# A change to a kernel

A Trainium2 kernel in raw Bass for eight cores. Each change is traced through the code before it is run; then its result is given, and at the end why.

## The inputs

From the reference program:

~~~python
kernel_name = 'mk_adaln_ffn_d2_seqx_r4_e9cbd0'
~~~

The reference program's inputs, by name, type and shape, before any split over the cores:

~~~text
x: float32 [64, 64, 1024]
cond_128: float32 [64, 128]
fside_S_0: float32 [64]
L0_cond_W0: float32 [128, 128]
L0_cond_b0: float32 [128]
L0_cond_W1: float32 [128, 128]
L0_cond_b1: float32 [128]
L0_cond_W2: float32 [128, 8]
L0_cond_b2: float32 [8]
L0_cond_weight: float32 [8, 64, 64, 1]
L0_cond_bias_k: float32 [8, 64]
L0_ffn_A: float32 [64, 16, 1024]
L0_ffn_B: float32 [64, 1024, 16]
L0_ffn_Wr: float32 [64, 1024]
L1_cond_weight: float32 [64, 16, 9]
L1_cond_c_weight: float32 [64, 128]
L1_ffn_qw: int32 [1024, 1024]
L1_ffn_sw: float32 []
L1_ffn_bias: float32 [1024]
~~~

## The kernel

This version passes the check below. Parts that the changes do not touch are left out, as marked.

~~~python
import numpy as np
import concourse.bass as bass
from concourse import mybir
from contextlib import ExitStack
NCORES = 8
def adaln_ffn_core(nc, x, xa, mlp, rowvec, mixk, wr, a1, an, b, q, conv_taps, sw, bias, out):
    f32, f32r, bf16, i32 = mybir.dt.float32, mybir.dt.float32r, mybir.dt.bfloat16, mybir.dt.int32
    ALU, ACT, AX = mybir.AluOpType, mybir.ActivationFunctionType, mybir.AxisListType
    P = 128
    T, _, L = x.shape
    NG, CG = 4, 16
    C = NG * CG
    BT = P // C
    NB = BT * T
    NK = rowvec.shape[1] // T - C // T
    ROWS = T * P
    E = HID = P
    LC = L // P
    KX = wr.shape[1] // LC
    JC = an.shape[0]
    R = JC * P // KX
    D = NO = L
    HALF = 512
    KH = JC // 2
    SCALING = 32.0 / R
    LOWEST = -3.4028234663852886e38
    PH = P // CG
    M = L // PH
    PAD = 4
    NQ = 2
    OG = C // NG
    assert M == P and PH * OG == P and BT == 2 and NB * C == ROWS == HALF and D == 2 * HALF and JC * P == 2 * HALF
    EMB, W0, B0, W1, B1, W2 = 0, NB, NB + HID, NB + HID + 1, NB + 2 * HID + 1, NB + 2 * HID + 2
    B2, FSIDE = 0, T * NK
    WK = 0
    CW = WK + C * NK
    OWN = CW + C
    DIAG = OWN + BT
    BIAS_K = DIAG + NK
    BIAS_OWN = BIAS_K + P
    MIXK = BIAS_OWN + NK
    with ExitStack() as ctx:
        base = -(-nc.sbuf_base // 64) * 64
        SIZE = {f32: 4, f32r: 4, i32: 4, bf16: 2}
        free = [base]
        def sb(name, shape, dt=f32, at=free):
            size = SIZE[dt]
            for n in shape[1:]:
                size *= n
            here = at[0]
            at[0] += -(-size // 32) * 32
            return nc.alloc_sbuf_tensor_at(name, shape, dt, offset=here)
# ... lines 53 to 55 left out
        NRAW = 4
# ... lines 57 to 79 left out
        NLATE = 3
        early_at = [b_hi_end - NLATE * D * 4]
# ... lines 82 to 115 left out
        bias_terms = sb("bias_terms", [P, T, P], f32, xb_at)
        bias_lo_at = [xb_at[0]]
        bias_lo = sb("bias_lo", [P, T, P], f32r, bias_lo_at)
        sc_t = sb("sc_t", [P, ROWS], f32, xb_at)
        agg_w = sb("agg_w", [P, T, P], f32, xb_at)
        prod = sb("prod", [P, 2, C, NK], f32, xb_at)
        assert xb_at[0] <= xb_end
        bias_hi = sb("bias_hi", [P, T, P], f32r, stage_at)
        ones_r = sb("ones_r", [P, P], f32r, stage_at)
        assert stage_at[0] <= stage_end
        mlp_sb = sb("mlp_sb", [P, NB + 2 * HID + 2 + NK], f32, early_at)
        mixk_sb = sb("mixk_sb", [P, MIXK], f32, early_at)
        rowvec_sb = sb("rowvec_sb", [1, T * NK + C], f32, early_at)
        h_mlp = sb("h_mlp", [HID, 2, NB], f32, early_at)
        h_own = sb("h_own", [HID, T, P], f32, early_at)
        ones = sb("ones", [P, P], f32, early_at)
        l_max = sb("l_max", [P, T], f32, early_at)
        l_sum = sb("l_sum", [P, T], f32, early_at)
        l_inv = sb("l_inv", [P, T], f32, early_at)
        l_exp = sb("l_exp", [P, T, NK], f32, early_at)
        att = sb("att", [P, T, NK], f32, early_at)
        att_diag = sb("att_diag", [P, T, NK], f32, early_at)
        att_own = sb("att_own", [P, T], f32, early_at)
        agg_sum = sb("agg_sum", [P, 2, C], f32, early_at)
        rsw = sb("rsw", [P, KX], f32, early_at)
        warm = sb("warm", [P, 1], f32, early_at)
        assert early_at[0] <= b_hi_end
        s_pre = sb("s_pre", [P, T, KX], f32, early2_at)
        s_all = sb("s_all", [P, T, KX], f32, early2_at)
        best = sb("best", [P, T, 2, 8], f32, early2_at)
        b_own_terms = sb("b_own_terms", [P, T, NK], f32, early2_at)
        b_own = sb("b_own", [P, T], f32, early2_at)
# ... lines 148 to 150 left out
        gates = sb("gates", [P, T, P // KX, KX], f32, early2_at)
        ctx_own = sb("ctx_own", [NB, C], f32, early2_at)
        filler = sb("filler", [P, HALF], bf16, early2_at)
        assert early2_at[0] <= b_lo_end
        s_cut = prod[:, 0, :, :].rearrange("p c k -> p (c k)")[:, 0:T * KX].rearrange("p (t k) -> p t k", k=KX)
        s_rest = prod[:, 1, :, :].rearrange("p c k -> p (c k)")[:, 0:T * KX].rearrange("p (t k) -> p t k", k=KX)
        s_exp = prod[:, 0, :, :].rearrange("p c k -> p (c k)")[:, T * KX:2 * T * KX].rearrange("p (t k) -> p t k", k=KX)
        ctx_rows = nc.dram_tensor("ctx_rows", [NB, C], f32, kind="Internal").ap()
        x1_phases = nc.dram_tensor("x1_phases", [T, PH, P, M], f32, kind="Internal").ap()
        ps = ctx.enter_context(nc.psum_tensor("ps", [P, 8, HALF], f32))
        P0 = (0, 1, 2, 3)
        SC_T, SMALL, AGG_B = 4, 5, 7
        MLP, LOGITS, CTX = 0, 2 * NB, 2 * NB + T * NK
        P1 = (6, 7, 0, 1)
        SC, RSW, G_T = 0, T * KX, 6
        MIX = ((2, 3, 4, 5), (6, 7, 0, 1), (6, 7, 0, 1), (6, 7, 0, 1))
        X1 = (2, 3)
        Z = (4, 6)
        Y = (0, 1)
        def sem(name):
            return ctx.enter_context(nc.semaphore(name))
        mlp_in, rowvec_in, mixk_in = sem("mlp_in"), sem("rowvec_in"), sem("mixk_in")
        x_in = [sem(f"x_in{t}") for t in range(T)]
        wr_in, taps_in, bias_in = sem("wr_in"), sem("taps_in"), sem("bias_in")
        raw_in = [sem(f"raw_in{i}") for i in range(len(slots))]
        zeroed, consts, filler_sb = sem("zeroed"), sem("consts"), sem("filler_sb")
        hid_ps, hid_sb, h_own_sb, logits_ps = sem("hid_ps"), sem("hid_sb"), sem("h_own_sb"), sem("logits_ps")
        soft, soft_exp, att_sb, att_own_sb = sem("soft"), sem("soft_exp"), sem("att_sb"), sem("att_own_sb")
        x_hi_sb, x_lo_sb = sem("x_hi_sb"), sem("x_lo_sb")
        a0_hi_sb, a1_hi_sb, a0_lo_sb, a1_lo_sb = sem("a0_hi_sb"), sem("a1_hi_sb"), sem("a0_lo_sb"), sem("a1_lo_sb")
        step_ps, p_ps, p_hi_sb, p_lo_sb = sem("step_ps"), sem("p_ps"), sem("p_hi_sb"), sem("p_lo_sb")
        mix_step, agg_w_sb, agg_hi_sb, agg_lo_sb = sem("mix_step"), sem("agg_w_sb"), sem("agg_hi_sb"), sem("agg_lo_sb")
        ones_r_sb, bias_hi_sb, bias_lo_sb = sem("ones_r_sb"), sem("bias_hi_sb"), sem("bias_lo_sb")
        bias_terms_sb, agg_b_ps, agg_b_sb = sem("bias_terms_sb"), sem("agg_b_ps"), sem("agg_b_sb")
        ctx_ps, ctx_sb, ctx_out, ctx_in = sem("ctx_ps"), sem("ctx_sb"), sem("ctx_out"), sem("ctx_in")
        b_own_step = sem("b_own_step")
        wr_hi_sb, wr_lo_sb, rsw_sb, rs_sb = sem("wr_hi_sb"), sem("wr_lo_sb"), sem("rsw_sb"), sem("rs_sb")
        sc_t_ps, sc_t_sb, s_pre_ps, s_pre_sb, sc_ps = (sem("sc_t_ps"), sem("sc_t_sb"), sem("s_pre_ps"), sem("s_pre_sb"),
                                                       sem("sc_ps"))
        gate_step, gate_exp, gates_sb, g_t_ps, g_t_sb = (sem("gate_step"), sem("gate_exp"), sem("gates_sb"),
# ... lines 191 to 202 left out
        LOADS = [(("xa", 0), 4), (("xa", 1), 5), (("xa", 2), 6), (("xa", 3), 7), (("xa", 4), 8), (("xa", 5), 9),
# ... lines 204 to 209 left out
        ORDER = [load for load, _ in LOADS]
        SLOT = dict(LOADS)
        SOURCE = {"xa": xa, "a1": a1, "an": an, "b": b, "q": q}
        def users(which, n):
            place = ORDER.index((which, n))
            return [load for load in ORDER[:place] if SLOT[load] == SLOT[which, n]]
        def raw_of(which, n):
            return slots[SLOT[which, n]]
        def raw_arrived(which, n):
            return raw_in[SLOT[which, n]], 16 * (len(users(which, n)) + 1)
        def upper(plane):
            return plane.bitcast(bf16).rearrange("p (n two) -> p n two", two=2)[:, :, 1]
        def a_lo_of(c):
            return a_lo[:, c, :]
        def a1_raw(c):
            return raw_of("a1", c // 2)[:, c % 2 * HALF:(c % 2 + 1) * HALF]
        def pair(t, half):
            at = MIX[t][2 * half]
            return ps[:, at:at + 2, :].rearrange("p k n -> p (k n)").rearrange("p (c u n) -> p c u n", u=2, n=P)
        block = ctx.enter_context(nc.Block())
        @block.sync
        def _(sp):
            def raw_free(which, n):
                if which == "xa":
                    sp.wait_ge(x_lo_sb, n + 1)
                    sp.wait_ge(a0_lo_sb, n + 1)
                elif which == "a1":
                    sp.wait_ge(a1_lo_sb, 2 * n + 2)
                elif which == "an":
                    sp.wait_ge(rs_sb, n + 1)
                elif which == "b":
                    sp.wait_ge(b_lo_sb, n + 1)
                else:
                    sp.wait_ge(q_sb, n + 1)
            def load(which, n):
                if users(which, n):
                    raw_free(*users(which, n)[-1])
                slot = SLOT[which, n]
                dst = slots[slot][:, :]
                sp.dma_start(dst.bitcast(i32) if which == "q" else dst, SOURCE[which][n, :, :]).then_inc(raw_in[slot], 16)
            sp.dma_start(mlp_sb[:, :], mlp).then_inc(mlp_in, 16)
            load("xa", 0)
            sp.dma_start(rowvec_sb[:, :], rowvec).then_inc(rowvec_in, 16)
            load("xa", 1)
            load("xa", 2)
            sp.dma_start(mixk_sb[:, :], mixk).then_inc(mixk_in, 16)
            load("xa", 3)
            load("xa", 4)
# ... lines 258 to 264 left out
            for n in range(3):
                load("b", n)
            sp.wait_ge(ctx_sb, 1)
            sp.dma_start(ctx_rows, ctx_own[:, :]).then_inc(ctx_out, 16)
            for n in range(4, JC):
                load("an", n)
# ... lines 271 to 284 left out
            sp.dma_start(taps_raw[:, :, :, :].rearrange("p q g n -> p (q g n)"), conv_taps).then_inc(taps_in, 16)
            sp.dma_start(sw_bc[:, :], sw.broadcast_to([P, 1])).then_inc(bias_in, 16)
            sp.dma_start(bias_bc[:, :], bias.broadcast_to([P, NO])).then_inc(bias_in, 16)
            sp.dma_start(ctx_bc[:, :], ctx_rows.rearrange("(one b) o -> one (b o)", one=1)
                         .broadcast_to([P, NB * C])).then_inc(ctx_in, 16)
            for n in range(LC):
                load("q", n)
            def to_runs(t):
                sp.wait_ge(x1_ph_sb, 2 * (t + 1))
                sp.dma_start(x1_phases[t].rearrange("h r m -> r h m"), x1_ph[:, :, :]).then_inc(x1_phases_in[t], 16)
                if t == 0:
                    sp.wait_ge(runs_zeroed, 2)
                else:
                    sp.wait_ge(runs_lo_sb, BT * t)
                sp.wait_ge(x1_phases_in[t], 16)
                for lo, m0 in ((0, 1), (PAD, 0)):
                    sp.dma_start(runs[lo * CG:(lo + PAD) * CG, :, m0:m0 + M],
                                 x1_phases[t, PAD - lo:2 * PAD - lo, :, :].rearrange("h (c a) m -> (h c) a m", c=CG)).then_inc(runs_in[t], 16)
            def store(t):
                for h in range(2):
                    sp.wait_ge(y_sb, 2 * t + h + 1)
                    hs = slice(h * HALF, (h + 1) * HALF)
                    sp.dma_start(out[t, :, hs], xb[:, t, hs]).then_inc(y_out, 16)
# ... lines 308 to 313 left out
        def _(pool):
            pool.memset(ident[:, :], 0.0).then_inc(zeroed, 1)
            pool.wait_ge(zeroed, 1)
            pool.affine_select(out=ident[:, :], in_=ident[:, :], compare_op=ALU.not_equal, fill=1.0,
                               base=0, pattern=[[-1, P]], channel_multiplier=1).then_inc(consts, 1)
            pool.memset(ones[:, :], 1.0).then_inc(consts, 1)
            def add_bias(t):
                pool.wait_ge(x1_sb, 2 * (t + 1))
                pool.tensor_tensor(xb[:, t, :], xb[:, t, :], bias_bc[:, :], ALU.add).then_inc(x1_bias, 1)
            pool.wait_ge(mixk_in, 16)
            pool.wait_ge(att_own_sb, 2)
            pool.tensor_tensor(bias_terms[:, :, :], mixk_sb[:, BIAS_K:BIAS_K + P].unsqueeze(1).broadcast_to([P, T, P]),
                               att_own[:, :].unsqueeze(2).broadcast_to([P, T, P]), ALU.mult).then_inc(bias_terms_sb, 1)
            pool.wait_ge(bias_in, 32)
            for t in range(T):
                add_bias(t)
        @block.scalar
        def _(act):
            act.wait_ge(consts, 1)
            act.activation(warm[:, :], ident[:, 0:1], ACT.Gelu)
            act.wait_ge(mlp_in, 16)
            for n, at in enumerate((B0, B1)):
                act.wait_ge(hid_ps, n + 1)
                act.activation(h_mlp[:, n, :], ps[:, SMALL, MLP + n * NB:MLP + (n + 1) * NB], ACT.Gelu,
                               bias=mlp_sb[:, at:at + 1]).then_inc(hid_sb, 1)
            def xa_lead(c):
                act.wait_ge(*raw_arrived("xa", c))
                act.activation(x_hi[:, c, :], raw_of("xa", c)[:, 0:ROWS], ACT.Copy).then_inc(x_hi_sb, 1)
                act.activation(a_hi[:, c, :], raw_of("xa", c)[:, ROWS:ROWS + HALF], ACT.Copy).then_inc(a0_hi_sb, 1)
            def a_lead(c):
                if c < LC - 1:
                    act.wait_ge(step_ps, c + 1)
                else:
                    act.wait_ge(p_ps, T)
                act.wait_ge(*raw_arrived("a1", c // 2))
                act.activation(a_hi[:, c, :], a1_raw(c), ACT.Copy).then_inc(a1_hi_sb, 1)
            def row_sum(n):
                act.wait_ge(*raw_arrived("an", n))
                act.activation(raw_of("an", n)[:, :], raw_of("an", n)[:, :], ACT.Copy,
                               accum_out=rs_t[:, n:n + 1]).then_inc(rs_sb, 1)
            def p_lead(half, t):
                act.wait_ge(p_ps, T * half + t + 1)
                act.activation(p_hi[:, t, half * HALF:(half + 1) * HALF], ps[:, (P0, P1)[half][t], :],
                               ACT.Copy).then_inc(p_hi_sb, 1)
            def agg_lead(t):
                act.wait_ge(agg_w_sb, t + 1)
                act.activation(agg_hl[:, t, 0, :], agg_w[:, t, :], ACT.Copy).then_inc(agg_hi_sb, 1)
            def b_lead(n):
                act.wait_ge(*raw_arrived("b", n))
                if n == 0:
                    act.wait_ge(a1_lo_sb, LC)
                elif n <= 4:
                    act.wait_ge(rs_sb, n)
                if n >= JC - NLATE:
                    act.wait_ge(sc_ps, 1)
                act.activation(b_hi[:, n, :], raw_of("b", n)[:, :], ACT.Copy).then_inc(b_hi_sb, 1)
            def q_float(n):
                act.wait_ge(*raw_arrived("q", n))
                act.activation(q_hi[:, n, :], raw_of("q", n)[:, :].bitcast(i32), ACT.Copy).then_inc(q_sb, 1)
            def hg_lead(t, half):
                act.wait_ge(hg_sb, 2 * t + half + 1)
                act.activation(hg_hi[:, half * KH:(half + 1) * KH, t * P:(t + 1) * P], stage[:, half, :, :],
                               ACT.Copy).then_inc(hg_hi_sb, 1)
            def runs_lead(t):
                act.wait_ge(runs_in[t], 32)
                if t >= 1:
                    act.wait_ge(conv_ps, BT * t)
                for bt in range(BT):
                    gs = slice(bt * NG, (bt + 1) * NG)
                    act.activation(runs_hi[:, gs, :], runs[:, gs, :], ACT.Copy).then_inc(runs_hi_sb, 1)
            def z_lead(t):
                act.wait_ge(z_sb, BT * (t + 1))
                if t >= 2:
                    act.wait_ge(y_ps, 2 * (t - 1))
                for h in range(2):
                    hs = slice(h * PH // 2, (h + 1) * PH // 2)
                    act.activation(z_hi[t % 2][:, hs, :], z[:, hs, :], ACT.Copy).then_inc(z_hi_sb, 1)
            act.activation(warm[:, :], ident[:, 0:1], ACT.Exp)
            xa_lead(0)
            xa_lead(1)
            xa_lead(2)
            xa_lead(3)
            act.wait_ge(soft, 2)
            act.activation(l_exp[:, :, :], l_exp[:, :, :], ACT.Exp).then_inc(soft_exp, 1)
            xa_lead(4)
            act.wait_ge(wr_in, 16)
            act.activation(wr_parts[:, :, 0:KX], wr_raw[:, :, :], ACT.Copy).then_inc(wr_hi_sb, 1)
            xa_lead(5)
            xa_lead(6)
            act.wait_ge(ctx_ps, 1)
            act.activation(ctx_own[:, :], ps[0:NB, SMALL, CTX:CTX + C], ACT.Copy).then_inc(ctx_sb, 1)
            xa_lead(7)
            act.wait_ge(consts, 2)
            act.activation(ones_r[:, :], ones[:, :], ACT.Copy).then_inc(ones_r_sb, 1)
            act.wait_ge(bias_terms_sb, 1)
            act.activation(bias_hi[:, :, :], bias_terms[:, :, :], ACT.Copy).then_inc(bias_hi_sb, 1)
            a_lead(0)
            a_lead(1)
            a_lead(2)
            agg_lead(0)
            a_lead(3)
            a_lead(4)
            agg_lead(1)
            act.wait_ge(agg_b_ps, 1)
            act.activation(agg_b[:, :, :].rearrange("p t n -> p (t n)"), ps[:, AGG_B, :], ACT.Copy).then_inc(agg_b_sb, 1)
            a_lead(5)
            row_sum(0)
# ... lines 421 to 425 left out
            act.wait_ge(sc_t_ps, 1)
            act.activation(sc_t[:, :], ps[:, SC_T, :], ACT.Copy).then_inc(sc_t_sb, 1)
            row_sum(3)
            a_lead(7)
# ... lines 430 to 436 left out
            act.wait_ge(gate_step, 2)
            act.activation(s_exp, s_exp, ACT.Exp).then_inc(gate_exp, 1)
            row_sum(7)
            b_lead(1)
# ... lines 441 to 446 left out
            act.wait_ge(g_t_ps, 1)
            act.activation(g_t[:, :], ps[:, G_T, :], ACT.Copy).then_inc(g_t_sb, 1)
            b_lead(6)
            hg_lead(0, 0)
# ... lines 451 to 456 left out
            act.wait_ge(taps_in, 16)
            act.activation(taps[:, :, :, 0, :], taps_raw[:, :, :, :], ACT.Copy).then_inc(taps_hi_sb, 1)
            act.wait_ge(p_ps, 2 * T)
            act.wait_ge(h_ps, 8)
# ... lines 461 to 471 left out
        def _(dve):
            dve.memset(filler[:, :], 1.0).then_inc(filler_sb, 1)
            def xa_rest(c):
                dve.wait_ge(x_hi_sb, c + 1)
                dve.tensor_tensor(x_lo[:, c, :], raw_of("xa", c)[:, 0:ROWS], x_hi[:, c, :].bitcast(f32),
                                  ALU.subtract).then_inc(x_lo_sb, 1)
                dve.wait_ge(a0_hi_sb, c + 1)
                dve.tensor_tensor(a_lo_of(c), raw_of("xa", c)[:, ROWS:ROWS + HALF], a_hi[:, c, :].bitcast(f32),
                                  ALU.subtract).then_inc(a0_lo_sb, 1)
            def a_rest(c):
                dve.wait_ge(a1_hi_sb, c + 1)
                dve.tensor_tensor(a_lo_of(c), a1_raw(c), a_hi[:, c, :].bitcast(f32), ALU.subtract).then_inc(a1_lo_sb, 1)
            def mix_terms(t):
                kernels = mixk_sb[:, WK:WK + C * NK].rearrange("p (o k) -> p o k", k=NK)
                dve.tensor_tensor(prod[:, t % 2, :, :], kernels, att[:, t, :].unsqueeze(1).broadcast_to([P, C, NK]),
                                  ALU.mult).then_inc(mix_step, 1)
            def mix_sum(t):
                dve.wait_ge(mix_step, 2 * t + 1)
                dve.tensor_reduce(agg_sum[:, t % 2, :], prod[:, t % 2, :, :], AX.X, ALU.add).then_inc(mix_step, 1)
                dve.wait_ge(mix_step, 2 * t + 2)
                dve.tensor_tensor(agg_w[:, t, :].rearrange("p (c b g) -> p c b g", b=BT, g=NG),
                                  agg_sum[:, t % 2, :].rearrange("p (c g) -> p c g", g=NG).unsqueeze(2).broadcast_to([P, CG, BT, NG]),
                                  mixk_sb[:, OWN:OWN + BT].unsqueeze(1).unsqueeze(3).broadcast_to([P, CG, BT, NG]),
                                  ALU.mult).then_inc(agg_w_sb, 1)
            def agg_rest(t):
                dve.wait_ge(agg_hi_sb, t + 1)
                dve.tensor_tensor(agg_hl[:, t, 1, :], agg_w[:, t, :], agg_hl[:, t, 0, :].bitcast(f32),
                                  ALU.subtract).then_inc(agg_lo_sb, 1)
            def p_rest(half, t):
                ks = slice(half * HALF, (half + 1) * HALF)
                dve.wait_ge(p_hi_sb, T * half + t + 1)
                dve.tensor_tensor(p_lo[:, t, ks], ps[:, (P0, P1)[half][t], :], p_hi[:, t, ks].bitcast(f32),
                                  ALU.subtract).then_inc(p_lo_sb, 1)
            def gated_sum(t):
                for half in range(2):
# ... lines 507 to 514 left out
                for half in range(2):
                    dve.wait_ge(h_lead, 2 * t + half + 1)
                    dve.tensor_tensor(stage[:, half, :, :], pair(t, half)[:, :, 1, :], stage[:, half, :, :],
                                      ALU.add).then_inc(h_sum, 1)
            def gated(t):
                ts = slice(t * P, (t + 1) * P)
                for half in range(2):
                    dve.wait_ge(h_sum, 2 * t + half + 1)
                    dve.tensor_tensor(stage[:, half, :, :], stage[:, half, :, :],
                                      g_t[:, ts].unsqueeze(1).broadcast_to([P, KH, P]), ALU.mult).then_inc(hg_sb, 1)
            def hg_rest(t):
                for half in range(2):
                    cs, ts = slice(half * KH, (half + 1) * KH), slice(t * P, (t + 1) * P)
                    dve.wait_ge(hg_hi_sb, 2 * t + half + 1)
                    dve.tensor_tensor(hg_lo[:, cs, ts], stage[:, half, :, :], hg_hi[:, cs, ts].bitcast(f32),
                                      ALU.subtract).then_inc(hg_lo_sb, 1)
            def b_rest(n):
                dve.wait_ge(b_hi_sb, n + 1)
                if n == JC - NLATE:
                    dve.wait_ge(g_t_ps, 1)
                dve.tensor_tensor(b_lo[:, n, :], raw_of("b", n)[:, :], b_hi[:, n, :].bitcast(f32),
                                  ALU.subtract).then_inc(b_lo_sb, 1)
            def x1_half(t, h):
                xs = xb[:, t, h * HALF:(h + 1) * HALF]
                dve.wait_ge(x1_ps, 2 * t + h + 1)
                dve.wait_ge(x_in[t], 16)
                if t >= 1 and h == 0:
                    dve.wait_ge(x1_phases_in[t - 1], 16)
                dve.scalar_tensor_tensor(out=x1_ph[:, :, h * HALF // PH:(h + 1) * HALF // PH].rearrange("p h m -> p m h"),
                                         in0=ps[:, X1[h], :].rearrange("p (m h) -> p m h", h=PH), scalar=SCALING,
                                         in1=xs.rearrange("p (m h) -> p m h", h=PH),
                                         op0=ALU.mult, op1=ALU.add).then_inc(x1_ph_sb, 1)
                dve.scalar_tensor_tensor(out=xs, in0=ps[:, X1[h], :], scalar=SCALING, in1=xs,
                                         op0=ALU.mult, op1=ALU.add).then_inc(x1_sb, 1)
            def runs_rest(t):
                for bt in range(BT):
                    gs = slice(bt * NG, (bt + 1) * NG)
                    dve.wait_ge(runs_hi_sb, BT * t + bt + 1)
                    dve.tensor_tensor(runs_lo[:, gs, :], runs[:, gs, :], runs_hi[:, gs, :].bitcast(f32),
                                      ALU.subtract).then_inc(runs_lo_sb, 1)
            def z_sum(t):
                for bt in range(BT):
# ... lines 557 to 563 left out
                    if t >= 1 and bt == 0:
                        dve.wait_ge(z_hi_sb, 2 * t)
                    dve.tensor_tensor(zs, parts[:, 0, :, :, :], add, ALU.add).then_inc(z_step, 1)
                    dve.wait_ge(z_step, n + 1)
                    dve.tensor_tensor(zs, parts[:, 1, :, :, :], zs, ALU.add).then_inc(z_sb, 1)
            def z_rest(t):
                for h in range(2):
                    hs = slice(h * PH // 2, (h + 1) * PH // 2)
                    dve.wait_ge(z_hi_sb, 2 * t + h + 1)
                    dve.tensor_tensor(z_lo[t % 2][:, hs, :], z[:, hs, :], z_hi[t % 2][:, hs, :].bitcast(f32),
                                      ALU.subtract).then_inc(z_lo_sb, 1)
            def result(t):
                dve.wait_ge(x1_bias, t + 1)
                for h in range(2):
                    xs = xb[:, t, h * HALF:(h + 1) * HALF]
                    dve.wait_ge(y_ps, 2 * t + h + 1)
                    dve.scalar_tensor_tensor(out=xs, in0=ps[:, Y[h], :], scalar=sw_bc[:, 0:1], in1=xs,
                                             op0=ALU.mult, op1=ALU.add).then_inc(y_sb, 1)
            dve.wait_ge(hid_sb, 2)
            for t in range(T):
                dve.tensor_copy(h_own[:, t, :].rearrange("p (c b g) -> p c b g", b=BT, g=NG),
                                h_mlp[:, 1, t * BT:(t + 1) * BT].unsqueeze(1).unsqueeze(3).broadcast_to([HID, CG, BT, NG])
                                ).then_inc(h_own_sb, 1)
            xa_rest(0)
            xa_rest(1)
            xa_rest(2)
            logits = ps[:, SMALL, LOGITS:LOGITS + T * NK].rearrange("p (t k) -> p t k", k=NK)
            dve.wait_ge(logits_ps, 1)
            dve.tensor_reduce(l_max[:, :], logits, AX.X, ALU.max).then_inc(soft, 1)
            dve.wait_ge(soft, 1)
            dve.tensor_tensor(l_exp[:, :, :], logits, l_max[:, :].unsqueeze(2).broadcast_to([P, T, NK]),
                              ALU.subtract).then_inc(soft, 1)
            xa_rest(3)
            xa_rest(4)
            dve.wait_ge(soft_exp, 1)
            dve.tensor_reduce(l_sum[:, :], l_exp[:, :, :], AX.X, ALU.add).then_inc(soft, 1)
            dve.wait_ge(soft, 3)
            dve.reciprocal(l_inv[:, :], l_sum[:, :]).then_inc(soft, 1)
            dve.wait_ge(soft, 4)
            dve.tensor_tensor(att[:, :, :], l_exp[:, :, :], l_inv[:, :].unsqueeze(2).broadcast_to([P, T, NK]),
                              ALU.mult).then_inc(att_sb, 1)
            dve.wait_ge(mixk_in, 16)
            dve.wait_ge(att_sb, 1)
            dve.tensor_tensor(att_diag[:, :, :], att[:, :, :],
                              mixk_sb[:, DIAG:DIAG + NK].unsqueeze(1).broadcast_to([P, T, NK]), ALU.mult).then_inc(att_own_sb, 1)
            dve.tensor_tensor(b_own_terms[:, :, :], att[:, :, :],
                              mixk_sb[:, BIAS_OWN:BIAS_OWN + NK].unsqueeze(1).broadcast_to([P, T, NK]), ALU.mult).then_inc(b_own_step, 1)
            xa_rest(5)
            dve.wait_ge(att_own_sb, 1)
            dve.tensor_reduce(att_own[:, :], att_diag[:, :, :], AX.X, ALU.add).then_inc(att_own_sb, 1)
            dve.wait_ge(b_own_step, 1)
            dve.tensor_reduce(b_own[:, :], b_own_terms[:, :, :], AX.X, ALU.add).then_inc(b_own_step, 1)
            dve.wait_ge(wr_hi_sb, 1)
            dve.tensor_tensor(wr_parts[:, :, KX:2 * KX], wr_raw[:, :, :], wr_parts[:, :, 0:KX].bitcast(f32),
                              ALU.subtract).then_inc(wr_lo_sb, 1)
            xa_rest(6)
            mix_terms(0)
            xa_rest(7)
            mix_sum(0)
            mix_terms(1)
            dve.wait_ge(bias_hi_sb, 1)
            dve.tensor_tensor(bias_lo[:, :, :], bias_terms[:, :, :], bias_hi[:, :, :].bitcast(f32), ALU.subtract).then_inc(bias_lo_sb, 1)
            a_rest(0)
            a_rest(1)
            agg_rest(0)
            mix_sum(1)
            mix_terms(2)
            a_rest(2)
# ... lines 632 to 638 left out
            a_rest(5)
            dve.tensor_reduce(rsw[:, :], wr_raw[:, :, :].rearrange("p c k -> p k c"), AX.X, ALU.add).then_inc(rsw_sb, 1)
            a_rest(6)
            agg_rest(3)
            p_rest(0, 0)
            p_rest(0, 1)
            dve.wait_ge(s_pre_ps, 1)
            dve.tensor_reduce(s_pre[:, :, :], ps[:, SC_T, :].rearrange("p (t u k) -> p t k u", u=2, k=KX), AX.X, ALU.add).then_inc(s_pre_sb, 1)
            a_rest(7)
            p_rest(0, 2)
            p_rest(0, 3)
            b_rest(0)
            dve.wait_ge(sc_ps, 1)
            dve.tensor_copy(rsw_all[:, :], ps[:, SMALL, RSW:RSW + KX]).then_inc(b_own_step, 1)
            dve.wait_ge(b_own_step, 3)
            for t in range(T):
# ... lines 655 to 661 left out
            dve.wait_ge(gates_sb, 1)
            dve.tensor_tensor(s_exp, s_all[:, :, :], best[:, :, 0, 0:1].broadcast_to([P, T, KX]), ALU.subtract).then_inc(gate_step, 1)
            for t in range(T):
                last = dve.match_replace(s_cut[:, t, :], best[:, t, 0, :], s_all[:, t, :], LOWEST)
# ... lines 666 to 677 left out
            dve.scalar_tensor_tensor(out=s_exp, in0=s_rest, scalar=LOWEST, in1=s_exp,
                                     op0=ALU.is_equal, op1=ALU.mult).then_inc(gate_step, 1)
            dve.wait_ge(gate_step, 6)
            dve.tensor_reduce(e_sum[:, :], s_exp, AX.X, ALU.add).then_inc(gate_step, 1)
            dve.wait_ge(gate_step, 7)
            dve.reciprocal(e_inv[:, :], e_sum[:, :]).then_inc(gate_step, 1)
            dve.wait_ge(gate_step, 8)
            for u in range(P // KX):
                dve.tensor_tensor(gates[:, :, u, :], s_exp, e_inv[:, :].unsqueeze(2).broadcast_to([P, T, KX]),
                                  ALU.mult).then_inc(gates_sb, 1)
            b_rest(1)
            p_rest(1, 1)
# ... lines 690 to 707 left out
            dve.tensor_tensor(taps[:, :, :, 1, :], taps_raw[:, :, :, :], taps[:, :, :, 0, :].bitcast(f32),
                              ALU.subtract).then_inc(taps_lo_sb, 1)
            dve.wait_ge(taps_lo_sb, 1)
            dve.memset(runs[0:PAD * CG, :, 0:1], 0.0).then_inc(runs_zeroed, 1)
            dve.memset(runs[PAD * CG:P, :, M:M + 1], 0.0).then_inc(runs_zeroed, 1)
            dve.wait_ge(bias_in, 32)
            dve.wait_ge(ctx_in, 16)
# ... lines 715 to 745 left out
        def _(pe):
            def keep_clock(n):
                for _ in range(n):
                    pe.matmul(ps[:, P1[0], :], filler[:, 0:P], filler[:, :], start=True, stop=True)
            def hidden_part(bank, c, t, part, first, final):
                w, v = (x_hi, x_lo, x_hi)[part], (a_hi[:, c, :], upper(a_hi[:, c, :]), a_lo_of(c))[part]
                w = w[:, c, t * P:(t + 1) * P]
                if part >= 1:
                    w = upper(w)
                return pe.matmul(ps[:, bank, :], w, v,
                                 start=(first and part == 0), stop=(final and part == 2))
            def step(c):
                for part in range(3):
                    if part == 0:
                        pe.wait_ge(a0_hi_sb, c + 1)
                    elif part == 1:
                        pe.wait_ge(x_lo_sb, c + 1)
                    else:
                        pe.wait_ge(a0_lo_sb, c + 1)
                    for t in range(T):
                        last = hidden_part(P0[t], c, t, part, c == 0, c == LC - 1)
                        if c == LC - 1 and part == 2:
                            last.then_inc(p_ps, 1)
                if c < LC - 1:
                    last.then_inc(step_ps, 1)
            def rest_of(t, chunks):
                for c in chunks:
                    if t == 0:
                        pe.wait_ge(a1_lo_sb, c + 1)
                    hidden_part(P1[t], c, t, 0, c == 0, False)
                for c in chunks:
                    hidden_part(P1[t], c, t, 1, False, False)
                    last = hidden_part(P1[t], c, t, 2, False, c == LC - 1)
                if chunks[-1] == LC - 1:
                    last.then_inc(p_ps, 1)
            def scores_t(c):
                for part, v in enumerate((x_hi, x_lo)):
                    last = pe.matmul(ps[:, SC_T, :], wr_parts[:, c, :], v[:, c, :],
                                     start=(c == 0 and part == 0), stop=(c == LC - 1 and part == 1))
                if c == LC - 1:
                    last.then_inc(sc_t_ps, 1)
            def mixed(t):
                for odd in range(2):
                    at = odd * 2 * P
                    for n in range(odd, JC, 2):
                        pe.matmul(ps[:, MIX[t][n // 2], at:at + 2 * P], p_hi[:, t, n * P:(n + 1) * P],
                                  agg_hl[:, t, :, :].rearrange("p u n -> p (u n)"), start=True, stop=False)
                    for n in range(odd, JC, 2):
                        last = pe.matmul(ps[:, MIX[t][n // 2], at:at + P], p_lo[:, t, n * P:(n + 1) * P], upper(agg_hl[:, t, 0, :]),
                                         start=False, stop=True)
                        if odd == 1:
                            last.then_inc(h_ps, 1)
            def project(t):
                ts = slice(t * P, (t + 1) * P)
                def lead(h, c):
                    hs = slice(h * HALF, (h + 1) * HALF)
                    pe.matmul(ps[:, X1[h], :], hg_hi[:, c, ts], b_hi[:, c, hs], start=(c == 0), stop=False)
                def rest(h, c):
                    hs = slice(h * HALF, (h + 1) * HALF)
                    pe.matmul(ps[:, X1[h], :], upper(hg_lo[:, c, ts]), upper(b_hi[:, c, hs]), start=False, stop=False)
                    return pe.matmul(ps[:, X1[h], :], upper(hg_hi[:, c, ts]), b_lo[:, c, hs], start=False, stop=(c == JC - 1))
# ... lines 807 to 829 left out
            def convolve(t):
                for bt in range(BT):
                    pe.wait_ge(runs_lo_sb, BT * t + bt + 1)
                    if t >= 1:
                        pe.wait_ge(z_sb, BT * (t - 1) + bt + 1)
                    def lead(g, s):
                        at = g % 2 * 2 * P
                        return pe.matmul(ps[:, Z[bt] + g // 2, at:at + 2 * P], runs_hi[:, bt * NG + g, s:s + M],
                                         taps[:, s, g, :, :].rearrange("p u n -> p (u n)"), start=(s == 0), stop=(s == NQ - 1))
                    def rest(g, s):
                        at = g % 2 * 2 * P
                        pe.matmul(ps[:, Z[bt] + g // 2, at:at + P], runs_lo[:, bt * NG + g, s:s + M], upper(taps[:, s, g, 0, :]),
                                  start=False, stop=False)
# ... lines 843 to 860 left out
                    for c in range(LC):
                        if h == 0 and c % (LC // 2) == 0:
                            pe.wait_ge(z_lo_sb, 2 * t + c // (LC // 2) + 1)
                        last = pe.matmul(ps[:, Y[h], :], upper(z_lo[t % 2][:, c, :]), upper(q_hi[:, c, hs]),
                                         start=False, stop=(c == LC - 1))
                    last.then_inc(y_ps, 1)
            pe.wait_ge(filler_sb, 1)
            keep_clock(5)
            pe.wait_ge(mlp_in, 16)
            pe.matmul(ps[:, SMALL, MLP:MLP + NB], mlp_sb[:, W0:W0 + HID], mlp_sb[:, EMB:EMB + NB], start=True, stop=True).then_inc(hid_ps, 1)
            pe.wait_ge(hid_sb, 1)
            pe.matmul(ps[:, SMALL, MLP + NB:MLP + 2 * NB], mlp_sb[:, W1:W1 + HID], h_mlp[:, 0, :], start=True, stop=True).then_inc(hid_ps, 1)
            keep_clock(6)
            step(0)
            step(1)
            pe.wait_ge(consts, 2)
            pe.wait_ge(rowvec_in, 16)
            pe.wait_ge(hid_sb, 2)
            pe.matmul(ps[:, SMALL, LOGITS:LOGITS + T * NK], ones[0:1, :], rowvec_sb[:, B2:B2 + T * NK], start=True, stop=False)
            for t in range(T):
                at = LOGITS + t * NK
                pe.wait_ge(h_own_sb, t + 1)
                last = pe.matmul(ps[:, SMALL, at:at + NK], h_own[:, t, :], mlp_sb[:, W2:W2 + NK], start=False, stop=(t == T - 1))
            last.then_inc(logits_ps, 1)
            step(2)
            step(3)
            pe.wait_ge(mixk_in, 16)
            pe.matmul(ps[0:NB, SMALL, CTX:CTX + C], mlp_sb[:, EMB:EMB + NB], mixk_sb[:, CW:CW + C], start=True, stop=False)
            pe.matmul(ps[0:NB, SMALL, CTX:CTX + C], ones[0:1, 0:NB], rowvec_sb[:, FSIDE:FSIDE + C], start=False, stop=True).then_inc(ctx_ps, 1)
            step(4)
            step(5)
            pe.wait_ge(ones_r_sb, 1)
            pe.wait_ge(bias_hi_sb, 1)
            pe.matmul(ps[:, AGG_B, :], ones_r[:, :], bias_hi[:, :, :].rearrange("p t n -> p (t n)"), start=True, stop=False)
            pe.wait_ge(bias_lo_sb, 1)
            pe.matmul(ps[:, AGG_B, :], ones_r[:, :], bias_lo[:, :, :].rearrange("p t n -> p (t n)"),
                      start=False, stop=True).then_inc(agg_b_ps, 1)
            pe.wait_ge(wr_lo_sb, 1)
            for c in range(4):
                scores_t(c)
            step(6)
            for c in range(4, LC):
                pe.wait_ge(x_lo_sb, c + 1)
                scores_t(c)
            step(7)
            pe.wait_ge(consts, 1)
            pe.wait_ge(sc_t_sb, 1)
            for t in range(T):
                last = pe.transpose(ps[:, SC_T, t * P:(t + 1) * P], sc_t[:, t * P:(t + 1) * P], ident[:, :])
            last.then_inc(s_pre_ps, 1)
            rest_of(0, range(0, LC // 2))
            pe.wait_ge(hid_sb, 2)
            pe.wait_ge(soft, 2)
            pe.wait_ge(ctx_sb, 1)
            pe.wait_ge(rsw_sb, 1)
            pe.wait_ge(s_pre_sb, 1)
            pe.wait_ge(agg_w_sb, T)
            pe.matmul(ps[:, SMALL, RSW:RSW + KX], ones[:, :], rsw[:, :], start=True, stop=True)
            for t in range(T):
                at = SC + t * KX
                last = pe.matmul(ps[:, SMALL, at:at + KX], agg_w[:, t, :], s_pre[:, t, :], start=True, stop=True)
            last.then_inc(sc_ps, 1)
            rest_of(0, range(LC // 2, LC))
            rest_of(1, range(LC))
            pe.wait_ge(agg_lo_sb, T)
# ... lines 926 to 956 left out
def kernel(x, cond_128, fside_S_0, L0_cond_W0, L0_cond_b0, L0_cond_W1, L0_cond_b1, L0_cond_W2, L0_cond_b2,
# ... lines 958 to 961 left out
    P = 128
    x = np.asarray(x)
    batches, C, L = x.shape
    NB = batches // NCORES
    T = NB * C // P
    LC = L // P
    cond = np.asarray(cond_128)
    A, B, Wr, q = np.asarray(L0_ffn_A), np.asarray(L0_ffn_B), np.asarray(L0_ffn_Wr), np.asarray(L1_ffn_qw)
    KX, R, D = A.shape
    JC = KX * R // P
    NK = L0_cond_bias_k.shape[0]
    HALF = JC * P // 2
    an = A.transpose(1, 0, 2).reshape(JC * P, L)
    at = an.reshape(2, HALF, LC, P).transpose(0, 2, 3, 1)
# ... lines 976 to 978 left out
    PH = L // P
    qt = q.reshape(q.shape[0], P, PH).transpose(2, 1, 0)
    w = np.asarray(L1_cond_weight)
    CO, CG, TAPS = w.shape
    NG, BT = C // CG, P // C
    wk = np.asarray(L0_cond_weight).reshape(NK, NG, CG, NG, CG).transpose(4, 3, 2, 1, 0)
    wk = np.broadcast_to(wk[:, None], (CG, BT, NG, CG, NG, NK)).reshape(P, C * NK)
    own = np.zeros((CG, BT, NG, BT), np.float32)
    diag = np.zeros((CG, BT, NG, NK), np.float32)
    bias_rows = np.zeros((CG, BT, NG, CG, BT, NG), np.float32)
    bias_own = np.asarray(L0_cond_bias_k).reshape(NK, NG, CG).transpose(2, 1, 0)
    bias_own = np.broadcast_to(bias_own[:, None], (CG, BT, NG, NK)).reshape(P, NK)
    for bt in range(BT):
        own[:, bt, :, bt] = 1
        for k in range(NK):
            diag[k, bt, 0, k] = 1
            bias_rows[k, bt, 0, :, bt, :] = np.asarray(L0_cond_bias_k)[k].reshape(NG, CG).T
    mixk = np.concatenate([wk, np.asarray(L1_cond_c_weight).T, own.reshape(P, BT), diag.reshape(P, NK),
                           bias_rows.reshape(P, P), bias_own], 1)
    rowvec = np.concatenate([np.tile(np.asarray(L0_cond_b2), T), np.asarray(fside_S_0)])[None, :]
    padded = np.zeros((CO, CG, PH - 1 + 2 * PH), w.dtype)
    padded[:, :, PH - 1:PH - 1 + TAPS] = w
    p, s, h = np.arange(PH)[:, None, None], np.arange(2)[None, :, None], np.arange(PH)[None, None, :]
    bands = padded[:, :, s * PH + p - h + PH - 1].reshape(NG, CO // NG, CG, PH, 2, PH)
    bands = bands.transpose(3, 2, 4, 0, 5, 1).reshape(P, 2 * NG * P)
    shared = {"rowvec": rowvec, "mixk": mixk, "wr": wr, "a1": a1, "an": an.reshape(JC, P, L), "b": b, "q": qt,
              "conv_taps": bands, "sw": np.asarray(L1_ffn_sw).reshape(1, 1), "bias": np.asarray(L1_ffn_bias)[None, :]}
    shared = {name: np.ascontiguousarray(v) for name, v in shared.items()}
    inputs = []
    for core in range(NCORES):
        mine = slice(core * NB, (core + 1) * NB)
        mlp = np.concatenate([cond[mine].T, np.asarray(L0_cond_W0), np.asarray(L0_cond_b0)[:, None],
# ... lines 1011 to 1016 left out
    aps = {name: nc.dram_tensor(name, v.shape, mybir.dt.from_np(v.dtype), kind="ExternalInput").ap()
           for name, v in inputs[0].items()}
    out = nc.dram_tensor("out", (T, P, L), mybir.dt.float32, kind="ExternalOutput").ap()
# ... lines 1020 to 1023 left out
~~~

## The check

Each version is built for the chip and then run in the instruction-level simulator with its race detector on. The run must end, and the outputs must be finite and agree with the reference within bounds. A version can fail by a data race, a semaphore race, a deadlock, NaN or inf, wrong values, a read of memory that it has not written, or a refusal by the build. The simulator fills memory that was never written with NaN and refuses most reads of bytes that still belong to an earlier tile. The race detector takes semaphore waits and drains, with what follows from them, as order. Queue order serves between TensorE's matmuls and transposes, except in the row-tile case below; on another engine it does not order a compute instruction's write after an earlier compute instruction's read, whatever the distance. It also counts as data races, when nothing orders them, two engines on one PSUM bank and 32-partition quadrant, reads included; two matmuls from different row tiles of one tiling mode into one bank and quadrant; and two Pool instructions in which different Q7 cores both read or both write the same 16 partitions, the cores being counted from each operand's start partition. A wait on an engine's compute instruction covers its earlier compute instructions. Most reads of SBUF or PSUM bytes last written under another tensor's name are refused, padding included.

## Change 1, to the kernel above

~~~diff
--- before.py
+++ after.py
@@ -12,7 +12,7 @@
     C = NG * CG
     BT = P // C
     NB = BT * T
-    NK = rowvec.shape[1] // T - C // T
+    NK = rowvec.shape[1] - C - P - T
     ROWS = T * P
     E = HID = P
     LC = L // P
@@ -31,7 +31,7 @@
     OG = C // NG
     assert M == P and PH * OG == P and BT == 2 and NB * C == ROWS == HALF and D == 2 * HALF and JC * P == 2 * HALF
     EMB, W0, B0, W1, B1, W2 = 0, NB, NB + HID, NB + HID + 1, NB + 2 * HID + 1, NB + 2 * HID + 2
-    B2, FSIDE = 0, T * NK
+    B2, FSIDE, SEL, OF = 0, NK, NK + C, NK + C + P
     WK = 0
     CW = WK + C * NK
     OWN = CW + C
@@ -125,14 +125,14 @@
         assert stage_at[0] <= stage_end
         mlp_sb = sb("mlp_sb", [P, NB + 2 * HID + 2 + NK], f32, early_at)
         mixk_sb = sb("mixk_sb", [P, MIXK], f32, early_at)
-        rowvec_sb = sb("rowvec_sb", [1, T * NK + C], f32, early_at)
+        rowvec_sb = sb("rowvec_sb", [NB, NK + C + P + T], f32, early_at)
         h_mlp = sb("h_mlp", [HID, 2, NB], f32, early_at)
-        h_own = sb("h_own", [HID, T, P], f32, early_at)
         ones = sb("ones", [P, P], f32, early_at)
-        l_max = sb("l_max", [P, T], f32, early_at)
-        l_sum = sb("l_sum", [P, T], f32, early_at)
-        l_inv = sb("l_inv", [P, T], f32, early_at)
-        l_exp = sb("l_exp", [P, T, NK], f32, early_at)
+        l_max = sb("l_max", [NB, 1], f32, early_at)
+        l_sum = sb("l_sum", [NB, 1], f32, early_at)
+        l_inv = sb("l_inv", [NB, 1], f32, early_at)
+        l_exp = sb("l_exp", [NB, NK], f32, early_at)
+        l_of = sb("l_of", [NB, T, NK], f32, early_at)
         att = sb("att", [P, T, NK], f32, early_at)
         att_diag = sb("att_diag", [P, T, NK], f32, early_at)
         att_own = sb("att_own", [P, T], f32, early_at)
@@ -160,7 +160,7 @@
         ps = ctx.enter_context(nc.psum_tensor("ps", [P, 8, HALF], f32))
         P0 = (0, 1, 2, 3)
         SC_T, SMALL, AGG_B = 4, 5, 7
-        MLP, LOGITS, CTX = 0, 2 * NB, 2 * NB + T * NK
+        MLP, LOGITS, ATT, CTX = 0, 2 * NB, 2 * NB + NK, 2 * NB + (1 + T) * NK
         P1 = (6, 7, 0, 1)
         SC, RSW, G_T = 0, T * KX, 6
         MIX = ((2, 3, 4, 5), (6, 7, 0, 1), (6, 7, 0, 1), (6, 7, 0, 1))
@@ -174,8 +174,8 @@
         wr_in, taps_in, bias_in = sem("wr_in"), sem("taps_in"), sem("bias_in")
         raw_in = [sem(f"raw_in{i}") for i in range(len(slots))]
         zeroed, consts, filler_sb = sem("zeroed"), sem("consts"), sem("filler_sb")
-        hid_ps, hid_sb, h_own_sb, logits_ps = sem("hid_ps"), sem("hid_sb"), sem("h_own_sb"), sem("logits_ps")
-        soft, soft_exp, att_sb, att_own_sb = sem("soft"), sem("soft_exp"), sem("att_sb"), sem("att_own_sb")
+        hid_ps, hid_sb, logits_ps, att_ps = sem("hid_ps"), sem("hid_sb"), sem("logits_ps"), sem("att_ps")
+        soft, soft_exp, l_of_sb, att_sb, att_own_sb = sem("soft"), sem("soft_exp"), sem("l_of_sb"), sem("att_sb"), sem("att_own_sb")
         x_hi_sb, x_lo_sb = sem("x_hi_sb"), sem("x_lo_sb")
         a0_hi_sb, a1_hi_sb, a0_lo_sb, a1_lo_sb = sem("a0_hi_sb"), sem("a1_hi_sb"), sem("a0_lo_sb"), sem("a1_lo_sb")
         step_ps, p_ps, p_hi_sb, p_lo_sb = sem("step_ps"), sem("p_ps"), sem("p_hi_sb"), sem("p_lo_sb")
@@ -393,15 +393,13 @@
             xa_lead(1)
             xa_lead(2)
             xa_lead(3)
-            act.wait_ge(soft, 2)
-            act.activation(l_exp[:, :, :], l_exp[:, :, :], ACT.Exp).then_inc(soft_exp, 1)
+            act.wait_ge(soft, 3)
+            act.activation(l_exp[:, :], l_exp[:, :], ACT.Exp, accum_out=l_sum[:, :]).then_inc(soft_exp, 1)
             xa_lead(4)
             act.wait_ge(wr_in, 16)
             act.activation(wr_parts[:, :, 0:KX], wr_raw[:, :, :], ACT.Copy).then_inc(wr_hi_sb, 1)
             xa_lead(5)
             xa_lead(6)
-            act.wait_ge(ctx_ps, 1)
-            act.activation(ctx_own[:, :], ps[0:NB, SMALL, CTX:CTX + C], ACT.Copy).then_inc(ctx_sb, 1)
             xa_lead(7)
             act.wait_ge(consts, 2)
             act.activation(ones_r[:, :], ones[:, :], ACT.Copy).then_inc(ones_r_sb, 1)
@@ -579,29 +577,27 @@
                     dve.wait_ge(y_ps, 2 * t + h + 1)
                     dve.scalar_tensor_tensor(out=xs, in0=ps[:, Y[h], :], scalar=sw_bc[:, 0:1], in1=xs,
                                              op0=ALU.mult, op1=ALU.add).then_inc(y_sb, 1)
-            dve.wait_ge(hid_sb, 2)
-            for t in range(T):
-                dve.tensor_copy(h_own[:, t, :].rearrange("p (c b g) -> p c b g", b=BT, g=NG),
-                                h_mlp[:, 1, t * BT:(t + 1) * BT].unsqueeze(1).unsqueeze(3).broadcast_to([HID, CG, BT, NG])
-                                ).then_inc(h_own_sb, 1)
             xa_rest(0)
+            dve.wait_ge(rowvec_in, 16)
+            dve.wait_ge(logits_ps, 1)
+            dve.tensor_tensor(l_exp[:, :], ps[0:NB, SMALL, LOGITS:LOGITS + NK], rowvec_sb[:, B2:B2 + NK], ALU.add).then_inc(soft, 1)
+            dve.wait_ge(soft, 1)
+            dve.tensor_reduce(l_max[:, :], l_exp[:, :], AX.X, ALU.max).then_inc(soft, 1)
+            dve.wait_ge(soft, 2)
+            dve.tensor_scalar(out=l_exp[:, :], in0=l_exp[:, :], scalar1=l_max[:, 0:1], scalar2=None,
+                              op0=ALU.subtract).then_inc(soft, 1)
             xa_rest(1)
             xa_rest(2)
-            logits = ps[:, SMALL, LOGITS:LOGITS + T * NK].rearrange("p (t k) -> p t k", k=NK)
-            dve.wait_ge(logits_ps, 1)
-            dve.tensor_reduce(l_max[:, :], logits, AX.X, ALU.max).then_inc(soft, 1)
-            dve.wait_ge(soft, 1)
-            dve.tensor_tensor(l_exp[:, :, :], logits, l_max[:, :].unsqueeze(2).broadcast_to([P, T, NK]),
-                              ALU.subtract).then_inc(soft, 1)
             xa_rest(3)
-            xa_rest(4)
             dve.wait_ge(soft_exp, 1)
-            dve.tensor_reduce(l_sum[:, :], l_exp[:, :, :], AX.X, ALU.add).then_inc(soft, 1)
-            dve.wait_ge(soft, 3)
             dve.reciprocal(l_inv[:, :], l_sum[:, :]).then_inc(soft, 1)
             dve.wait_ge(soft, 4)
-            dve.tensor_tensor(att[:, :, :], l_exp[:, :, :], l_inv[:, :].unsqueeze(2).broadcast_to([P, T, NK]),
-                              ALU.mult).then_inc(att_sb, 1)
+            dve.scalar_tensor_tensor(out=l_of[:, :, :], in0=l_exp[:, :].unsqueeze(1).broadcast_to([NB, T, NK]), scalar=l_inv[:, 0:1],
+                                     in1=rowvec_sb[:, OF:OF + T].unsqueeze(2).broadcast_to([NB, T, NK]),
+                                     op0=ALU.mult, op1=ALU.mult).then_inc(l_of_sb, 1)
+            xa_rest(4)
+            dve.wait_ge(att_ps, 1)
+            dve.tensor_copy(att[:, :, :], ps[:, SMALL, ATT:ATT + T * NK].rearrange("p (t k) -> p t k", k=NK)).then_inc(att_sb, 1)
             dve.wait_ge(mixk_in, 16)
             dve.wait_ge(att_sb, 1)
             dve.tensor_tensor(att_diag[:, :, :], att[:, :, :],
@@ -616,6 +612,8 @@
             dve.wait_ge(wr_hi_sb, 1)
             dve.tensor_tensor(wr_parts[:, :, KX:2 * KX], wr_raw[:, :, :], wr_parts[:, :, 0:KX].bitcast(f32),
                               ALU.subtract).then_inc(wr_lo_sb, 1)
+            dve.wait_ge(ctx_ps, 1)
+            dve.tensor_tensor(ctx_own[:, :], ps[0:NB, SMALL, CTX:CTX + C], rowvec_sb[:, FSIDE:FSIDE + C], ALU.add).then_inc(ctx_sb, 1)
             xa_rest(6)
             mix_terms(0)
             xa_rest(7)
@@ -870,23 +868,20 @@
             pe.matmul(ps[:, SMALL, MLP:MLP + NB], mlp_sb[:, W0:W0 + HID], mlp_sb[:, EMB:EMB + NB], start=True, stop=True).then_inc(hid_ps, 1)
             pe.wait_ge(hid_sb, 1)
             pe.matmul(ps[:, SMALL, MLP + NB:MLP + 2 * NB], mlp_sb[:, W1:W1 + HID], h_mlp[:, 0, :], start=True, stop=True).then_inc(hid_ps, 1)
-            keep_clock(6)
+            keep_clock(2)
+            pe.wait_ge(hid_sb, 2)
+            pe.matmul(ps[0:NB, SMALL, LOGITS:LOGITS + NK], h_mlp[:, 1, :], mlp_sb[:, W2:W2 + NK], start=True, stop=True).then_inc(logits_ps, 1)
+            keep_clock(3)
             step(0)
             step(1)
-            pe.wait_ge(consts, 2)
-            pe.wait_ge(rowvec_in, 16)
-            pe.wait_ge(hid_sb, 2)
-            pe.matmul(ps[:, SMALL, LOGITS:LOGITS + T * NK], ones[0:1, :], rowvec_sb[:, B2:B2 + T * NK], start=True, stop=False)
-            for t in range(T):
-                at = LOGITS + t * NK
-                pe.wait_ge(h_own_sb, t + 1)
-                last = pe.matmul(ps[:, SMALL, at:at + NK], h_own[:, t, :], mlp_sb[:, W2:W2 + NK], start=False, stop=(t == T - 1))
-            last.then_inc(logits_ps, 1)
             step(2)
             step(3)
+            pe.wait_ge(rowvec_in, 16)
+            pe.wait_ge(l_of_sb, 1)
+            pe.matmul(ps[:, SMALL, ATT:ATT + T * NK], rowvec_sb[:, SEL:SEL + P], l_of[:, :, :].rearrange("p t k -> p (t k)"),
+                      start=True, stop=True).then_inc(att_ps, 1)
             pe.wait_ge(mixk_in, 16)
-            pe.matmul(ps[0:NB, SMALL, CTX:CTX + C], mlp_sb[:, EMB:EMB + NB], mixk_sb[:, CW:CW + C], start=True, stop=False)
-            pe.matmul(ps[0:NB, SMALL, CTX:CTX + C], ones[0:1, 0:NB], rowvec_sb[:, FSIDE:FSIDE + C], start=False, stop=True).then_inc(ctx_ps, 1)
+            pe.matmul(ps[0:NB, SMALL, CTX:CTX + C], mlp_sb[:, EMB:EMB + NB], mixk_sb[:, CW:CW + C], start=True, stop=True).then_inc(ctx_ps, 1)
             step(4)
             step(5)
             pe.wait_ge(ones_r_sb, 1)
@@ -910,7 +905,7 @@
             last.then_inc(s_pre_ps, 1)
             rest_of(0, range(0, LC // 2))
             pe.wait_ge(hid_sb, 2)
-            pe.wait_ge(soft, 2)
+            pe.wait_ge(att_sb, 1)
             pe.wait_ge(ctx_sb, 1)
             pe.wait_ge(rsw_sb, 1)
             pe.wait_ge(s_pre_sb, 1)
@@ -995,7 +990,14 @@
             bias_rows[k, bt, 0, :, bt, :] = np.asarray(L0_cond_bias_k)[k].reshape(NG, CG).T
     mixk = np.concatenate([wk, np.asarray(L1_cond_c_weight).T, own.reshape(P, BT), diag.reshape(P, NK),
                            bias_rows.reshape(P, P), bias_own], 1)
-    rowvec = np.concatenate([np.tile(np.asarray(L0_cond_b2), T), np.asarray(fside_S_0)])[None, :]
+    sel = np.zeros((T, BT, CG, BT, NG), np.float32)
+    of = np.zeros((T, BT, T), np.float32)
+    for bt in range(BT):
+        sel[:, bt, :, bt, :] = 1
+    for t in range(T):
+        of[t, :, t] = 1
+    rowvec = np.concatenate([np.tile(np.asarray(L0_cond_b2), (NB, 1)), np.tile(np.asarray(fside_S_0), (NB, 1)),
+                             sel.reshape(NB, P), of.reshape(NB, T)], 1)
     padded = np.zeros((CO, CG, PH - 1 + 2 * PH), w.dtype)
     padded[:, :, PH - 1:PH - 1 + TAPS] = w
     p, s, h = np.arange(PH)[:, None, None], np.arange(2)[None, :, None], np.arange(PH)[None, None, :]
~~~

### Trace

1. The diff, hunk by hunk.
- `NK` now comes from `rowvec.shape[1] - C - P - T`.
- `B2, FSIDE, SEL, OF` become 0, NK, NK+C, NK+C+P.
- SBUF: `rowvec_sb` becomes [NB, NK+C+P+T]. `h_own` goes. `l_max`, `l_sum`, `l_inv` become [NB, 1], `l_exp` becomes [NB, NK], and `l_of` [NB, T, NK] is new.
- Bank 5 (`SMALL`): `ATT` is placed after `LOGITS`, and `CTX` moves to 2*NB + (1+T)*NK.
- Semaphores: `h_own_sb` goes; `att_ps` and `l_of_sb` come.
- Scalar: the `Exp` waits `soft` 3 and accumulates into `l_sum`; the `ctx_own` copy goes.
- Vector: the softmax runs on NB rows, then `l_of`, then a copy from `ATT` to `att`. A later add writes `ctx_own`.
- Tensor: the logits matmul moves ahead of `step(0)`; one matmul writes `ATT` after `step(3)`; `CTX` is one matmul; `keep_clock(6)` becomes 2 and 3.
- Tensor, later: the wait on `soft` 2 becomes `att_sb` 1.
- Host: `rowvec` gets NB rows with `sel` and `of`.

2. Shapes. T=4, C=64, NB=8, BT=2, P=128. Host `rowvec` concatenates [8, NK], [8, 64], `sel.reshape(NB, P)` = [8, 128] and `of.reshape(NB, T)` = [8, 4]. The width is NK+196, so `NK` is recovered. Row index is t*BT+bt, matching the old `h_mlp[:, 1, t * BT:(t + 1) * BT]`. The `ATT` matmul gives, at partition (c, bt, g) and column (t, k), the sum over rows of sel times l_of. `of` keeps only rows of that t and `sel` keeps the row of that bt, so one row survives: the softmax of batch t*BT+bt. The values are right.

3. Space. `h_own` held 4*128*4 = 2048 bytes per partition. `rowvec_sb` grows from 4NK+64 to NK+196 words, at most 132 words or 528 bytes before 32-byte rounding. `l_exp` at 4NK words becomes NK, and `l_of` adds 4NK. The region shrinks for the small NK allowed here (NK cannot exceed CG = 16, since `diag[k, ...]` indexes CG). This closes.

4. Softmax chain. `soft` counts: add 1, max 2, `tensor_scalar` 3, reciprocal 4. The vector queue waits `soft` 1 before the max and `soft` 2 before the subtract. Scalar waits `soft` 3, then does `Exp` in place with `accum_out=l_sum`. Vector waits `soft_exp` 1 before the reciprocal and `soft` 4 before `scalar_tensor_tensor`. All increments of `soft` are by the vector engine, each after a wait on the previous one. Each read has its producer waited for. `rowvec_in` 16 is waited before the first use of `B2`. Is any operand illegal? The add has one PSUM input and one SBUF input, and every SBUF operand starts at partition 0, so the two-quadrant condition does not arise.

5. Deadlock? Logits need `hid_sb` 2, from scalar Gelus before any `xa_lead`. Vector does `xa_rest(0)`, needing `xa_lead(0)`, then logits: no wait back. Tensor `step(3)` needs `a0_lo_sb` 4 from `xa_rest(3)`, which precedes the `soft_exp` wait. `xa_lead(4)` follows the `Exp`, which waits `soft` 3, issued before `xa_rest(1)`. Vector then waits `att_ps` 1 after `xa_rest(4)`; tensor reaches `ATT` after `step(3)` and `l_of_sb` 1. `ctx_ps` 1 is waited before `xa_rest(6)`, and the `CTX` matmul precedes `step(4)`. No cycle among these.

6. Removed waits. Tensor lost `consts` 2 early. The next use of `ones` is `pe.matmul(... ones[:, :], rsw[:, :] ...)`. Before it stands `pe.wait_ge(ones_r_sb, 1)`, and scalar increments that after `act.wait_ge(consts, 2)`. Order follows. `pe.wait_ge(rowvec_in, 16)` was kept before `SEL` is read. The old `h_own_sb` waits guarded only a buffer that is gone.

7. Bank 5, access by access. Tensor writes MLP part 0, scalar reads it, and `hid_sb` 1 orders part 1. Scalar reads part 1, and `pe.wait_ge(hid_sb, 2)` orders the logits matmul. Vector reads logits in the add (`soft` 1). The `ATT` matmul waits `l_of_sb` 1, a later vector instruction, so the read is covered. Up to here every pair is ordered.

8. The next pair: what stands between the `ATT` matmul and the `CTX` matmul? The tensor code is:
`pe.matmul(ps[:, SMALL, ATT:...], ...).then_inc(att_ps, 1)`
`pe.wait_ge(mixk_in, 16)`
`pe.matmul(ps[0:NB, SMALL, CTX:CTX + C], ...).then_inc(ctx_ps, 1)`.
The vector side is `dve.wait_ge(att_ps, 1)` and `dve.tensor_copy(att[:, :, :], ps[:, SMALL, ATT:...]).then_inc(att_sb, 1)`. The copy reads bank 5 on partitions 0-127. The `CTX` matmul writes bank 5, partitions 0-7, quadrant 0.

9. Is that pair ordered either way? For the copy before the matmul, tensor would need `att_sb` 1 or a later vector increment. Its waits up to `CTX` reach only `l_of_sb` 1, whose instruction precedes the copy; `mixk_in` is incremented by a load that has no such dependence. For the matmul before the copy, vector would need `ctx_ps` 1; that wait comes later, after the `wr_parts` subtraction. `att_ps` 1 covers `ATT` and earlier tensor work, not the following `CTX`. Neither direction holds. Disjoint columns do not help: the Trainium skill's PSUM page says collisions go by bank × 32-partition quadrant, reads against a TensorE write included.

10. Did the former code have this pair? There, logits reads preceded `xa_rest(3)` on the vector queue, and `step(3)` waits `x_lo_sb` 4 and `a0_lo_sb` 4 before `CTX`. The intervening steps supplied the order. Now `ATT` sits directly beside `CTX`, and `step(4)`, which waits `x_lo_sb` 5, comes after both; even that increment comes from `xa_rest(4)`, before the copy.

11. Remaining bank-5 places. The `ctx_own` add reads after `ctx_ps` 1, and the next tensor write to bank 5, the RSW matmul, waits `att_sb` 1 and `ctx_sb` 1, covering both reads. The store of `ctx_own` waits `ctx_sb` 1. `keep_clock` writes bank 6, untouched by others then. The K=8 matmul starts at partition 0, as does the K=128 one, so no differing row tile start appears.

12. Weighing. Softmax values, space and waits close. The single fault is the unordered pair of the vector `tensor_copy` from `ATT` and the tensor `CTX` matmul in bank 5, quadrant 0. It exists in the dependence order on every schedule, and nothing found earlier would stop the run. The forecast is a data race on a PSUM bank.

Verdict before the run: it fails with a data race (chance of passing: 4 in 100).

### Result

The version failed with a data race.

~~~text
PsumBankConflict: PSUM bank conflict (core 0): DVE READ(ps) and the earlier PE WRITE(ps) both use PSUM bank 5, partitions 0-31, and nothing orders them: the earlier instruction is PE instruction #63 and engine DVE is only synchronized with PE instructions through #62.
Prior Instruction I-974 :  PE Matmult wait:S[mixk_in]>=16 out=[dt.float32@ps_set+2616:[[4096, 8], [1, 64]]] in=[dt.float32@mixk_sb_105_set+512:[[722, 128], [1, 64]], dt.float32@mlp_sb_104_set:[[274, 128], [1, 8]]] start_tensor_calc=True stop_tensor_calc=True tile_size=(128, 32) tile_position=(0, 0)  update:S[ctx_ps]++1
Current Instruction I-520 : DVE TensorCopy wait:S[att_ps]>=1 out=[dt.float32@att_114_set:[[32, 128], [1, 32]]] in=[dt.float32@ps_set+2584:[[4096, 128], [1, 32]]]  update:S[att_sb]++1
~~~

## Trying a fix

Steps 8 and 9 found it: the DVE copy I-520 from `ATT` against the PE `CTX` matmul I-974 (#63), bank 5, partitions 0-31; `att_ps` reaches only #62. Issuing `CTX` before `ATT` lets `att_ps` cover both and adds no wait.

~~~diff
--- before.py
+++ after.py
@@ -879,8 +879,8 @@
             pe.wait_ge(rowvec_in, 16)
             pe.wait_ge(l_of_sb, 1)
+            pe.wait_ge(mixk_in, 16)
+            pe.matmul(ps[0:NB, SMALL, CTX:CTX + C], mlp_sb[:, EMB:EMB + NB], mixk_sb[:, CW:CW + C], start=True, stop=True).then_inc(ctx_ps, 1)
             pe.matmul(ps[:, SMALL, ATT:ATT + T * NK], rowvec_sb[:, SEL:SEL + P], l_of[:, :, :].rearrange("p t k -> p (t k)"),
                       start=True, stop=True).then_inc(att_ps, 1)
-            pe.wait_ge(mixk_in, 16)
-            pe.matmul(ps[0:NB, SMALL, CTX:CTX + C], mlp_sb[:, EMB:EMB + NB], mixk_sb[:, CW:CW + C], start=True, stop=True).then_inc(ctx_ps, 1)
             step(4)
             step(5)
~~~

`l_of_sb` 1 still stands before both matmuls and covers the logits read. `att_ps` 1 then covers both writes, and the next write to bank 5 waits `att_sb` and `ctx_sb`. The columns are disjoint and neither matmul accumulates, so the second `start=True` harms nothing. The copy now also depends on `mixk_in`, a load without a wait back. The remaining risk is a second fault in left-out lines; a pass is likely. Chance of passing: 90 in 100.

The patched version passed the check.

The run confirms that the `CTX` write and the copy are now ordered and that the outputs hold; the patched version was not run on a chip. It cures the race and keeps the change. It gives up the independence of `ATT` from `mixk_in` and the `CTX` matmul. Another place for `CTX` is after `step(5)`, whose `x_lo_sb` 6 comes after the copy; that was not tried.

## Why change 1 failed

A semaphore wait on a compute instruction covers that instruction and its engine's earlier compute instructions, not the next one. Disjoint columns give no protection, since the Trainium skill's PSUM page keeps engines apart by bank × 32-partition quadrant. Before the change, `step(3)` supplied the order, as step 10 tells. On a chip, an overlap of the write and the read gives `PSUM_COLLISION`, status 1004, and mostly wrong data for the reader; whether they would overlap in time was not run.

The trace in hindsight. Steps 8 and 9 decided it: they named the pair and closed both directions. Step 10 rightly named the former protection.

The patched version keeps the rest of the change and only swaps the two matmuls, with the `mixk_in` wait moved along. Its pass shows that the check finds no second fault behind the first. The finding rests on no left-out line.

To carry over. When several matmul outputs share a PSUM bank, check each access by another engine against every matmul into the same bank and quadrant, not only against the matmul whose semaphore it waits for. Each pair needs an order, and either direction serves. When a read moves later on its queue, check whether waits elsewhere used to cover it.
